# A change to a kernel

A Trainium2 kernel in raw Bass. Each change is traced through the code before it is run; then its result is given, and at the end why.

## The inputs

From the reference program:

~~~python
kernel_name = 'mk_audio_tower_d1_tok_audfeat512_r4_ed8c6d'
~~~

The reference program's inputs, by name, type and shape:

~~~text
x: float32 [64, 375, 128]
L0_tok_W_in: float32 [4, 128, 128]
L0_tok_b_in: float32 [4, 128]
L0_tok_W_out: float32 [4, 128, 128]
L0_tok_b_out: float32 [4, 128]
L0_tok_core_diag: float32 [5, 128]
L0_attn_Q: float32 [8, 128, 128]
L0_attn_V: float32 [8, 128, 16]
L0_ffn_gate_w: float32 [8, 128]
L0_ffn_w1: float32 [8, 512, 128]
L0_ffn_w2: float32 [8, 128, 512]
L0_ffn_w3: float32 [8, 512, 128]
L0_ffn_sw1: float32 [512, 128]
L0_ffn_sw2: float32 [128, 512]
~~~

## The kernel

This version passes the check below. Parts that the changes do not touch are left out, as marked.

~~~python
from contextlib import ExitStack
import concourse.bass as bass
from concourse import mybir
F32 = mybir.dt.float32
BF16 = mybir.dt.bfloat16
I32 = mybir.dt.int32
U32 = mybir.dt.uint32
ALU = mybir.AluOpType
ACT = mybir.ActivationFunctionType
AX = mybir.AxisListType
D = 128
BATCH = 64
FRAMES = 374
TOK = FRAMES // 2
PAIRS = BATCH // 2
HALF = 192
COLS = 2 * HALF
RT = COLS // 128
M1 = TOK - 128
# ... lines 20 to 26 stand in the diff
INNER = 512
# ... lines 28 to 34 stand in the diff
EPS = 1e-5
FIRST_FULL, LAST_FULL = 4, PAIRS - 4
BANKED = 4
LISTED = 8
SHARED_UP = ((PAIRS, 0), (PAIRS, 4), (PAIRS, 6), (PAIRS, 8), (PAIRS, 11), (PAIRS + 1, 2))
SHARED_DOWN = ((PAIRS, 4), (PAIRS, 7), (PAIRS, 9), (PAIRS + 1, 1), (PAIRS + 1, 5))
# ... lines 41 to 47 stand in the diff
def wait_apart(eng, sem, count, met):
    if not isinstance(count, int):
        count = eng.to_reg(count)
        eng.wait_ge(met, 1)
    wait(eng, sem, count)
def iterations(eng, step):
    for it in range(-2, FIRST_FULL):
# ... lines 55 to 59 left out
    for it in range(FIRST_FULL + 2 * turns, PAIRS + 2):
        step(it, it % 2)
def tiles(eng, step, ready=None):
    for t in range(LISTED):
        step(t, t, 0)
    if ready:
        ready()
    with eng.Fori(1, TILES // LISTED - 1) as turn:
        for n in range(LISTED):
            step(turn * LISTED + n, n, turn)
    for t in range((TILES // LISTED - 1) * LISTED, TILES):
        step(t, t % LISTED, t // LISTED)
def has(tile):
    return not isinstance(tile, int) or 0 <= tile < TILES
def runs(pair):
    return not isinstance(pair, int) or 0 <= pair < PAIRS
def tower(nc, xT, w_in, b_in, w_out, b_out, core, q_w, v_w, gate_w, w1, w3, w2, sw1, sw2, out):
    ctx = ExitStack()
    with ctx:
        def sb(name, shape, dt=F32):
            return ctx.enter_context(nc.sbuf_tensor(name, shape, dt))
        def sem(name):
            return ctx.enter_context(nc.semaphore(name))
# ... lines 83 to 95 left out
        sw1_sb = sb("sw1_sb", [128, INNER])
        sw2_sb = sb("sw2_sb", [128, INNER])
        ident = sb("ident", [128, 128])
        before = sb("before", [128, 128], BF16)
# ... lines 100 to 102 left out
        valid_hi = sb("valid_hi", [128, RT])
        valid = sb("valid", [128, RT])
        pad_far = sb("pad_far", [128, RT])
        xin = sb("xin", [128, 2, FRAMES])
        x_sq = sb("x_sq", [128, 2, FRAMES])
        xl = [sb(f"xl{i}", [128, 2, FRAMES]) for i in range(LAYERS)]
        sq = [sb(f"sq{i}", [128, 2, FRAMES]) for i in range(LAYERS)]
        z = [sb(f"z{i}", [128, 2, FRAMES]) for i in range(LAYERS + 1)]
        z_sum = sb("z_sum", [128, 2, FRAMES])
        pooled = sb("pooled", [128, COLS])
# ... lines 113 to 119 left out
        xnT = [sb(f"xnT{i}", [128, COLS]) for i in range(2)]
        QX = HEADS * COLS
# ... lines 122 to 125 left out
        prob = [wide[:, 2 * QX:2 * QX + 3 * COLS].rearrange("p (r n) -> p r n", r=3),
# ... lines 127 to 143 stand in the diff
        top_f = sb("top_f", [128, RT])
        is_top = sb("is_top", [128, RT, E])
        chosen = sb("chosen", [128, RT, E], BF16)
# ... lines 147 to 157 stand in the diff
        zero8 = sb("zero8", [1, E])
        list_start = sb("list_start", [1, E])
        count = sb("count", [1, E])
# ... lines 161 to 163 left out
        past_n = sb("past_n", [1, TILES, E])
        t_exp = sb("t_exp", [1, TILES])
# ... lines 166 to 182 stand in the diff
        pT0_ps, pT1_ps, pv_ps, d_ps = bank
        mix_ps, b_ps = side_ps[:, 0:512], side_ps[:, 512:1024]
        up_ps = (pT0_ps, pT1_ps, score_ps[:, 0:512], score_ps[:, 512:1024])
        y_ps = (d_ps, b_ps)
# ... lines 187 to 200 stand in the diff
            return a * 16 + u - (1 if isinstance(a, int) and a < 2 and u > 0 else 0)
        def last_pair(c):
            return isinstance(c, int) and c == PAIRS - 1
        def scores_in(c, n):
            ps = side_ps if last_pair(c) and n % 4 >= 2 else score_ps
            at = 512 * (n % 2)
            return ps[:, at:at + 2 * TOK].rearrange("p (t n) -> p t n", t=2)
        def scores_free(c, n):
# ... lines 209 to 240 stand in the diff
        def _(sp):
            sp.dma_start(w_in_sb[:, :, :], w_in).then_inc(s["mixer_weights"], 16)
            sp.dma_start(xin[:, :, :], xT[:, 0:2 * FRAMES].rearrange("p (a n) -> p a n", a=2)).then_inc(s["xin_loaded"], 16)
# ... lines 244 to 246 left out
            sp.dma_start(w2_sb[:, :], w2).then_inc(s["expert_weights"], 16)
# ... lines 248 to 270 stand in the diff
                if runs(a) and (not isinstance(nxt, int) or nxt < PAIRS):
                    wait(sp, s["mix_mm"], a * 16 + 2)
                    wait(sp, s["x_squared"], a * 2 + 2)
# ... lines 274 to 294 stand in the diff
                    sp.wait_ge(s["z0_act"], PAIRS * 2)
# ... lines 296 to 302 left out
            sp.wait_ge(s["score_mm"], PAIRS * STEPS)
            sp.wait_ge(s["pT_tr"], PAIRS * STEPS)
            for k in range(PAIRS):
                if 2 <= k < PAIRS - XS:
                    load_xs(k + XS)
                if k < 2 * E:
# ... lines 309 to 337 stand in the diff
                    allow_small_or_imprecise_dtypes=True)
            gp.iota(next_place[:, :], pattern=[[CAP, E]], base=0, channel_multiplier=0,
                    allow_small_or_imprecise_dtypes=True)
            gp.iota(list_start[:, :], pattern=[[CAP, E]], base=0, channel_multiplier=0,
                    allow_small_or_imprecise_dtypes=True)
            gp.iota(tile_no[:, :], pattern=[[1, TILES]], base=0, channel_multiplier=0,
                    allow_small_or_imprecise_dtypes=True).then_inc(s["gp_const"], 1)
            gp.wait_ge(s["gp_const"], 5)
            gp.affine_select(out=ident[:, :], in_=ident[:, :], compare_op=ALU.not_equal, fill=1.0,
                             base=0, pattern=[[-1, 128]], channel_multiplier=1).then_inc(s["gp_const"], 1)
            gp.affine_select(out=before[:, :], in_=before[:, :], compare_op=ALU.is_gt, fill=0.0,
# ... lines 349 to 357 stand in the diff
            def step(it, par):
                a, b, d, e = it + 2, it + 1, it - 1, it - 2
                for n in range(STEPS):
# ... lines 361 to 381 left out
                    if runs(a) and n in (5, 8, 9, 11):
                        k = (5, 8, 9, 11).index(n)
                        for h in range(2):
# ... lines 385 to 392 left out
                            left = z[1] if k == 0 else z_sum
                            right = z[0] if k == 2 else z[i + 1]
# ... lines 395 to 441 stand in the diff
            act.dma_start(core_sb[:, :], core).then_inc(s["core_loaded"], 16)
# ... lines 443 to 458 left out
            def step(it, par):
                a, b, c, d = it + 2, it + 1, it, it - 1
                for n in range(STEPS):
# ... lines 462 to 480 left out
                    if n == 6 and runs(b):
                        wait(act, s["xn_tr"], b + 1)
                        act.activation(xnT[1 - par][:, :], b_ps[:, 0:COLS], ACT.Copy).then_inc(s["xnT_ok"], 1)
                    if runs(c):
                        if m == 0:
                            wait(act, s["pT_tr"], (c * 4 + hp - 1) * 3)
# ... lines 487 to 493 stand in the diff
                        mixer_tanh(a, 4 * hp + 1 + m)
# ... lines 495 to 499 left out
                    if n == 10 and runs(b):
                        wait(act, s["h_out"], b + 1)
                        wait(act, s["h2_ok"], (b - 1) * 2)
                        act.activation(h_res[1 - par][:, :, :], h_raw[:, :, :], ACT.Copy).then_inc(s["h_kept"], 1)
            iterations(act, step)
            for k in range(PAIRS):
                if k >= 2:
# ... lines 507 to 515 stand in the diff
                if has(t):
                    w = act.value_load(tab_w[0:1, bass.ds(t, 1)], min_val=0, max_val=(E - 1) * INNER)
                    wait(act, s["up_mm"], (t - SLOTS) * 2 + 2)
                    act.activation(up_w[n % SLOTS][:, 0, :], w1_sb[:, bass.ds(w, INNER)], ACT.Copy)\
                       .then_inc(s["w1_ok"], 1)
# ... lines 521 to 534 left out
            xgT_copy(0, 0)
# ... lines 536 to 542 stand in the diff
        def _(dve):
            dve.memset(ones[:, :], 1.0)
# ... lines 545 to 556 stand in the diff
                for b in range(2):
# ... lines 558 to 560 left out
            for i in range(LAYERS):
# ... lines 562 to 574 stand in the diff
                for t in range(RT):
                    wait_apart(dve, s[stat], n * RT + t + 1, s["gp_const"])
                    dve.bn_aggr(mv[:, t, :], st[:, t, :]).then_inc(s[mean], 1)
            def merge(pair, g, p):
                tr = d_ps[:, 0:COLS].rearrange("p (n v) -> p n v", v=VW)
                wait(dve, s["oT_tr"], pair * 2 + g + 1)
                dve.reciprocal(rden[:, :], tr[:, :, HD]).then_inc(s["rden_ok"], 1)
                wait(dve, s["rden_ok"], pair * 2 + g + 1)
                dve.tensor_tensor(attn[:, :, :], tr[:, :, 0:HD],
                                  rden[:, :].rearrange("p (n o) -> p n o", o=1).to_broadcast([128, RT * 4, HD]),
                                  ALU.mult).then_inc(s["attn_ok"], 1)
# ... lines 586 to 593 stand in the diff
            def pool(b, h):
                wait(dve, s["z_added"], b * 8 + 6 + h + 1)
# ... lines 596 to 602 stand in the diff
                src = b_ps[:, 0:COLS].rearrange("p (b n) -> p b n", b=2)
                dve.tensor_copy(qx[p][:, j // 2, :, HALF * (j % 2):HALF * (j % 2) + HALF], src).then_inc(s["qx_ok"], 1)
            def weighted_copy(g):
                src = pv_ps[:, 0:COLS].rearrange("p (b n) -> p b n", b=2)
# ... lines 607 to 610 left out
            def choose(e):
# ... lines 612 to 618 left out
                dve.tensor_copy(top_f[:, :], top_i[:, :, 0]).then_inc(s["topf_ok"], 1)
                wait(dve, s["topf_ok"], e + 1)
# ... lines 621 to 624 left out
                wait(dve, s["istop_ok"], e + 1)
# ... lines 626 to 632 stand in the diff
                dve.tensor_tensor(place[:, :, :], rank,
                                  next_place[:, :].rearrange("p (o e) -> p o e", o=1).to_broadcast([128, RT, E]),
                                  ALU.add).then_inc(s["place_ok"], 1)
                wait(dve, s["place_ok"], e + 1)
                dve.tensor_tensor(next_place[:, :], next_place[:, :], d_ps[:, RT * E:RT * E + E],
                                  ALU.add).then_inc(s["next_ok"], 1)
                dve.tensor_tensor(place_of[:, :, :], place[:, :, :], chosen[:, :, :], ALU.mult)\
                   .then_inc(s["placeof_ok"], 1)
# ... lines 641 to 649 stand in the diff
                dve.tensor_copy(xv[p][:, :, :, 0:HD], heads[:, 0::2, :, :])
                for half in range(2):
                    x = dve.tensor_copy(xv_tail[p][64 * half:64 * half + 64, half, :, 0:HD],
                                        heads[64 * half:64 * half + 64, 1, :, :])
# ... lines 654 to 665 stand in the diff
                    hp, m = divmod(n, 3)
# ... lines 667 to 699 left out
                    if n == 4 and runs(b):
                        wait(dve, s["rstd1_ok"], b + 1)
                        for t in range(RT):
# ... lines 703 to 721 stand in the diff
# ... lines 722 to 724 left out
                    if n == 11 and runs(d):
                        wait(dve, s["xn2_tr"], d + 1)
                        wait(dve, s["xn2T_stored"], d * 16)
                        dve.tensor_copy(xn2T[:, :], d_ps[:, 0:COLS]).then_inc(s["xn2T_ok"], 1)
            iterations(dve, step)
            n = 0
            def done(ins):
                nonlocal n
                n += 1
# ... lines 734 to 739 stand in the diff
            done(dve.tensor_copy(ntile[:, :], ntile_i[:, :]))
            done(dve.tensor_tensor_scan(ends[:, :], ntile[:, :], zero8[:, :], 0.0, ALU.add, ALU.add))
            for lo, hi in ((0, LISTED), (LISTED, TILES)):
# ... lines 743 to 750 left out
                done(dve.tensor_reduce(t_exp[:, part], past[:, part, :], AX.X, ALU.add))
# ... lines 752 to 759 stand in the diff
            for k in range(len(ADDED) + 1, PAIRS - 1):
                add_shared(k)
            dve.wait_ge(s["up_weights"], 32 * E)
# ... lines 763 to 766 left out
                    dve.tensor_copy(up_w[n % SLOTS][:, 1, :], w3_sb[:, bass.ds(w, INNER)]).then_inc(s["w3_ok"], 1)
            def hidden(t, n):
# ... lines 769 to 776 left out
                wait(dve, s["down_mm"], t - 1)
                dve.scalar_tensor_tensor(hidT[n % 2][:, :], gate_u[:, :], 0.5, up_ps[2 + n % 2][:, :], ALU.mult, ALU.mult)\
                   .then_inc(s["hid_ok"], 1)
            def step2(t, n, turn):
                up_copy(t + 2, n + 2)
# ... lines 782 to 790 stand in the diff
# ... lines 791 to 794 left out
        def _(pe):
# ... lines 796 to 845 left out
            def scores_of(c, n, p):
# ... lines 847 to 855 left out
                for t in range(2):
                    half = t if m == 1 else m // 2
                    if m == 1:
# ... lines 859 to 865 stand in the diff
                wait(pe, s["pTB_ok"], (q * 4 + hp) * 2 + half - 1)
                probs_T(hp, half, 256 * half)
            def tails_T(q, hp):
                wait(pe, s["exp_ok"], q * STEPS + 3 * hp + 3)
                wait(pe, s["pTA_ok"], q * 4 + hp + 1)
# ... lines 871 to 910 left out
            def shared_up(k):
                if k == 0:
                    pe.wait_ge(s["shared_weights"], 32)
                    pe.wait_ge(s["exp_ok"], PAIRS * STEPS)
                pe.wait_ge(xs_in[k % XS], (k // XS + 1) * 16)
# ... lines 916 to 922 stand in the diff
                    pe.wait_ge(s["pTA_ok"], PAIRS * 4)
                    pe.wait_ge(s["pTB_ok"], PAIRS * 8)
                elif k >= 2:
# ... lines 926 to 937 stand in the diff
                a, b, c, d, e = it + 2, it + 1, it, it - 1, it - 2
                for n in range(STEPS):
                    hp, m = divmod(n, 3)
# ... lines 941 to 985 left out
# ... lines 986 to 992 stand in the diff
                            g = pe.matmul(d_ps[:, t * E:t * E + E], xn2T[:, t * 128:t * 128 + 128],
                                          gate_sb[:, :], start=True, stop=True)
                        g.then_inc(s["gate_mm"], 1)
# ... lines 996 to 1072 left out
    rows = r.results[0]["out_rows"].reshape(BATCH, HALF, D)
    return rows[:, :TOK, :]
~~~

## The check

Each version is built for the chip and then run in the instruction-level simulator with its race detector on. The run must end, and the outputs must be finite and agree with the reference within bounds. A version can fail by a data race, a semaphore race, a deadlock, NaN or inf, wrong values, a read of memory that it has not written, or a refusal by the build. The simulator fills memory that was never written with NaN and refuses most reads of bytes that still belong to an earlier tile.

## Change 1, to the kernel above

~~~diff
--- before.py
+++ after.py
@@ -20,7 +20,6 @@
 LAYERS = 4
 HEADS = 8
 STEPS = 12
-SECOND = 2 * 192 - TOK
 HD = 16
 VW = 32
 E = 8
@@ -28,7 +27,9 @@
 NC = INNER // 128
 TOKENS = BATCH * TOK
 CAP_TILES = -(-TOKENS // 128)
-CAP = CAP_TILES * 128
+REGION = CAP_TILES + 1
+CAP = REGION * 128
+IDW = D + 4
 TILES = (TOKENS + E * 127) // 128
 ROWS = PAIRS * COLS
 NO_ROW = 1 << 20
@@ -41,7 +42,8 @@
 ADDED = ((PAIRS, 5), (PAIRS, 8), (PAIRS + 1, 0), (PAIRS + 1, 3))
 SLOTS = 2
 XS = 4
-FIRST_IDS = PAIRS - 12
+BASES = 4
+FIRST_ROWS = PAIRS - 6
 def wait(eng, sem, count):
     if not (isinstance(count, int) and count <= 0):
         eng.wait_ge(sem, count)
@@ -127,17 +129,19 @@
                 sb("prob1", [128, 3, COLS])]
         w1_sb, w3_sb = wide[:, 0:E * INNER], wide[:, E * INNER:2 * E * INNER]
         pT0 = sb("pT0", [128, HEADS, 2, HALF])
+        pT0_flat = pT0[:, :, :, :].rearrange("p h b n -> p (h b n)")
         pT1 = sb("pT1", [128, HEADS, HALF])
         oT = sb("oT", [128, 2, COLS])
         rden = sb("rden", [128, RT * 4])
         attn = sb("attn", [128, RT * 4, HD])
-        rows = sb("rows", [128, RT, 2 * D])
+        rows = [sb(f"rows{i}", [128, RT, IDW + D]) for i in range(2)]
+        h2 = [r[:, :, IDW:IDW + D] for r in rows]
+        pad_row = sb("pad_row", [128, IDW])
         st2 = sb("st2", [128, RT, 6])
         mv2 = sb("mv2", [128, RT, 2])
         ve2 = sb("ve2", [128, RT])
         rstd2 = sb("rstd2", [128, RT])
-        xn2T_two = sb("xn2T", [128, 2, SECOND])
-        xn2T = xn2T_two[:, :, :].rearrange("p b n -> p (b n)")[:, 0:COLS]
+        xn2T = sb("xn2T", [128, COLS])
         logits = sb("logits", [128, RT, E])
         top = sb("top", [128, RT, 8])
         top_i = sb("top_i", [128, RT, 8], U32)
@@ -147,11 +151,12 @@
         place = sb("place", [128, RT, E])
         place_of = sb("place_of", [128, RT, E])
         place_f = sb("place_f", [128, RT])
-        place_i = sb("place_i", [128, RT], I32)
+        place_i = [sb(f"place_i{i}", [128, RT], I32) for i in range(2)]
+        place_all = sb("place_all", [128, PAIRS * RT], I32)
+        row_no = sb("row_no", [128, 1])
+        pad_place = sb("pad_place", [128, E], I32)
         next_place = sb("next_place", [128, E])
         ids_f = sb("ids_f", [128, RT])
-        ids = sb("ids", [128, RT], I32)
-        no_rows = sb("no_rows", [128, (E + 1) * CAP // 128], I32)
         count_i = sb("count_i", [1, E], I32)
         ntile_i = sb("ntile_i", [1, E], I32)
         ntile = sb("ntile", [1, E])
@@ -166,17 +171,21 @@
         t_skip = sb("t_skip", [1, TILES])
         t_row = sb("t_row", [1, TILES])
         t_row2 = sb("t_row2", [1, TILES])
+        t_row3 = sb("t_row3", [1, TILES])
         tab_row = sb("tab_row", [1, TILES], I32)
         tab_w = sb("tab_w", [1, TILES], I32)
-        tile_ids = [sb(f"tile_ids{i}", [128, 1], I32) for i in range(LISTED)]
-        got = [z[i][:, :, :].rearrange("p a n -> p (a n)")[:, 0:2 * D] for i in range(BANKED)]
+        tile_ids = [sb(f"tile_ids{i}", [128, 1], I32) for i in range(2)]
+        z_flat = [z[i][:, :, :].rearrange("p a n -> p (a n)") for i in range(LAYERS + 1)]
+        got = [z_flat[i][:, 0:IDW] for i in range(BANKED)]
+        y_base = [z_flat[i][:, IDW:IDW + D] for i in range(BANKED)]
         xgT = [xn[:, i, :] for i in range(2)]
         res = [h_raw[:, i, :] for i in range(2)]
         half_tanh, gate_u, *hidT = (
             m[:, :, :].rearrange("p a n -> p (a n)")[:, 0:INNER] for m in sq)
-        xs = [m[:, h, :] for m in (xin, x_sq) for h in range(2)]
-        base = [m[:, :, :].rearrange("p a n -> p (a n)")[:, 0:COLS].rearrange("p (t n) -> p t n", t=RT)
-                for m in (z[LAYERS], z_sum)]
+        xs = [m[:, :, :].rearrange("p a n -> p (a n)")[:, 0:COLS] for m in sq]
+        base = [m.rearrange("p (t n) -> p t n", t=RT)
+                for m in (z_flat[LAYERS][:, 0:COLS], z_sum[:, :, :].rearrange("p a n -> p (a n)")[:, 0:COLS],
+                          pooled[:, :], xnT[0][:, :])]
         bank = [ctx.enter_context(nc.psum_tensor(f"bank{i}", [128, 512], F32)) for i in range(4)]
         score_ps = ctx.enter_context(nc.psum_tensor("score_ps", [128, 1024], F32))
         side_ps = ctx.enter_context(nc.psum_tensor("side_ps", [128, 1024], F32))
@@ -187,14 +196,7 @@
         sh_ps = (score_ps[:, 0:512], score_ps[:, 512:1024], mix_ps, b_ps)
         ysh_ps = (pT0_ps, pT1_ps)
         def shared_of(k, c):
-            return xl[2 * (k % 2) + c // 2][:, c % 2, :]
-        def store_base(eng, k):
-            eng.wait_ge(s["base_ok"], k + 1)
-            for t, lo, hi, at in token_pieces():
-                eng.dma_start(row_store[k * COLS + at:k * COLS + at + hi - lo, D:2 * D], base[k % 2][lo:hi, t, :])\
-                   .then_inc(base_out[k % 2], 16)
-        def token_pieces():
-            return ((0, 0, 128, 0), (1, 0, M1, 128), (1, M1, 128, HALF), (2, 0, FRAMES - 256, HALF + 128 - M1))
+            return pT0_flat[:, (4 * (k % 2) + c) * COLS:(4 * (k % 2) + c + 1) * COLS]
         def mix_bank(a, u):
             return pT0_ps if isinstance(a, int) and a < 2 and u % 2 else mix_ps
         def mix_free(a, u):
@@ -209,32 +211,32 @@
             return c * STEPS + n - (3 if last_pair(c) and n >= 4 else 1)
         def probs_T_bank(n):
             return pT0_ps if n % 2 == 0 else pT1_ps
-        lists = nc.dram_tensor("lists", ((E + 1) * CAP, 1), I32, kind="Internal").ap()
-        row_store = nc.dram_tensor("row_store", (ROWS, 2 * D), F32, kind="Internal").ap()
-        xn2_store = nc.dram_tensor("xn2_store", (ROWS, D), F32, kind="Internal").ap()
-        xn2T_store = nc.dram_tensor("xn2T_store", (PAIRS * 128, FRAMES), F32, kind="Internal").ap()
+        sorted_rows = nc.dram_tensor("sorted_rows", (E * CAP + 128, IDW), F32, kind="Internal").ap()
+        sorted_y = nc.dram_tensor("sorted_y", (E * CAP + 128, D), F32, kind="Internal").ap()
+        h2_store = nc.dram_tensor("h2_store", (PAIRS * COLS, D), F32, kind="Internal").ap()
+        xn2T_store = nc.dram_tensor("xn2T_store", (PAIRS * 128, COLS), F32, kind="Internal").ap()
         s = {n: sem(n) for n in (
             "mixer_weights", "biases", "core_loaded", "attn_weights", "expert_weights", "shared_weights",
-            "filled", "lists_cleared",
+            "filled", "dummy_rows", "dummy_y",
             "gp_const", "dve_const", "core_ready",
             "xin_loaded", "x_squared", "mix_mm", "mix_act", "z0_act", "squared", "z_added", "pooled_ok",
             "hT_tr", "h_out", "stat1", "mean1", "var1_eps", "rstd1_ok", "xn_ok", "xn_tr", "xnT_ok",
             "qx_mm", "qx_ok", "xv_mm", "xv_ok", "h_kept",
             "score_mm", "max_ok", "exp_ok", "pT_tr", "pTA_ok", "pTB_ok", "pv_mm", "oT_ok", "oT_tr",
             "rden_ok", "attn_ok", "h2_ok", "stat2", "mean2", "var2_eps", "rstd2_ok", "xn2_ok",
-            "rows_stored", "xn2_tr", "xn2T_ok", "gate_mm", "logits_ok", "top_ok", "topi_ok", "topf_ok",
+            "xn2_tr", "xn2T_ok", "gate_mm", "logits_ok", "top_ok", "topi_ok", "topf_ok",
             "istop_ok", "chosen_ok", "rank_mm", "place_ok", "placeof_ok", "placef_ok", "placei_ok",
-            "next_ok", "ids_stepped", "ids_ok", "scattered",
+            "next_ok", "ids_stepped", "ids_ok", "place_kept", "pad_ok", "padded", "y_padded",
             "table_step", "table_ok",
-            "xn2_stored", "xn2T_stored", "up_weights", "sh_mm", "gelu_ok", "ysh_mm", "base_ok", "w1_ok", "w3_ok",
+            "h2_stored", "xn2T_stored", "up_weights", "sh_mm", "gelu_ok", "ysh_mm", "base_ok", "w1_ok", "w3_ok",
             "up_mm", "x_tr", "xgT_ok", "tanh_ok", "gate_ok", "hid_ok",
-            "down_mm", "res_ok")}
-        ids_in = [sem(f"ids_in{i}") for i in range(LISTED)]
+            "tile_ids_ok", "down_mm", "res_ok")}
         xs_in = [sem(f"xs_in{i}") for i in range(XS)]
-        base_in = [sem(f"base_in{i}") for i in range(2)]
-        base_out = [sem(f"base_out{i}") for i in range(2)]
+        base_in = [sem(f"base_in{i}") for i in range(BASES)]
+        scattered = [sem(f"scattered{i}") for i in range(2)]
+        y_scattered = [sem(f"y_scattered{i}") for i in range(BASES)]
         got_in = [sem(f"got_in{i}") for i in range(BANKED)]
-        base_got = [sem(f"base_got{i}") for i in range(BANKED)]
+        y_in = [sem(f"y_in{i}") for i in range(BANKED)]
         stored = [sem(f"stored{i}") for i in range(2)]
         block = ctx.enter_context(nc.Block())
         @block.sync
@@ -248,23 +250,25 @@
             sp.dma_start(sw1_sb[:, :], sw1).then_inc(s["shared_weights"], 16)
             sp.dma_start(sw2_sb[:, :], sw2).then_inc(s["shared_weights"], 16)
             sp.wait_ge(s["filled"], 1)
-            sp.dma_start(lists.rearrange("(p n) a -> p (n a)", p=128), no_rows[:, :]).then_inc(s["lists_cleared"], 16)
+            sp.dma_start(sorted_rows[E * CAP:E * CAP + 128, :], pad_row[:, :]).then_inc(s["dummy_rows"], 16)
+            sp.dma_start(sorted_y[E * CAP:E * CAP + 128, :], pad_row[:, 0:D]).then_inc(s["dummy_y"], 16)
             def load_xs(k):
                 if k >= XS:
                     sp.wait_ge(s["sh_mm"], (k - XS) * NC + NC)
                 sp.wait_ge(s["xn2T_stored"], (k + 1) * 16)
                 sp.dma_start(xs[k % XS], xn2T_store[k * 128:k * 128 + 128, :]).then_inc(xs_in[k % XS], 16)
-            def load_ids(t, n, turn):
-                wait(sp, stored[n % 2], ((turn - 1) * (LISTED // 2) + n // 2 + 1) * 16)
-                place_t = sp.value_load(tab_row[0:1, bass.ds(t, 1)], min_val=0, max_val=(E + 1) * CAP_TILES - 1)
-                sp.dma_start(tile_ids[n][:, :], lists[bass.ds(place_t * 128, 128), :]).then_inc(ids_in[n], 16)
             def load_base(k):
-                if k >= 2:
-                    sp.wait_ge(base_out[k % 2], k // 2 * 64)
-                sp.wait_ge(s["rows_stored"], (k + 1) * 80)
-                for t, lo, hi, at in token_pieces():
-                    sp.dma_start(base[k % 2][lo:hi, t, :], row_store[k * COLS + at:k * COLS + at + hi - lo, D:2 * D])\
-                      .then_inc(base_in[k % 2], 16)
+                if k >= BASES:
+                    sp.wait_ge(y_scattered[k % BASES], k // BASES * RT * 16)
+                sp.wait_ge(s["h2_stored"], (k + 1) * 16)
+                sp.dma_start(base[k % BASES], h2_store[k * COLS:(k + 1) * COLS, :].rearrange("(t p) x -> p t x", t=RT))\
+                  .then_inc(base_in[k % BASES], 16)
+            def load_rows(t, n):
+                place_t = sp.value_load(tab_row[0:1, bass.ds(t, 1)], min_val=0, max_val=E * REGION)
+                sp.dma_start(got[n % BANKED], sorted_rows[bass.ds(place_t * 128, 128), :]).then_inc(got_in[n % BANKED], 16)
+                return place_t
+            def load_y(place_t, n):
+                sp.dma_start(y_base[n % BANKED], sorted_y[bass.ds(place_t * 128, 128), :]).then_inc(y_in[n % BANKED], 16)
             def step(it, par):
                 a, d = it + 2, it - 1
                 nxt = a + 1
@@ -274,21 +278,18 @@
                     src = xT[:, bass.ds(nxt * (2 * FRAMES), 2 * FRAMES)]
                     sp.dma_start(xin[:, :, :], src.rearrange("p (a n) -> p a n", a=2)).then_inc(s["xin_loaded"], 16)
                 if isinstance(it, int) and it == PAIRS:
+                    sp.wait_ge(s["hT_tr"], PAIRS)
+                    sp.wait_ge(s["xv_mm"], PAIRS)
+                    sp.wait_ge(s["score_mm"], PAIRS * STEPS)
                     for k in range(2):
+                        load_base(k + 2)
                         load_xs(k + XS)
                 if runs(d):
-                    wait(sp, s["xn2_ok"], d * RT + RT)
-                    for t, lo, hi, at in ((0, 0, 128, 0), (1, 0, 64, 128), (1, 64, SECOND - 128, HALF + TOK),
-                                          (1, SECOND - 128, 128, HALF), (2, 0, 128, 256 - SECOND + HALF)):
-                        sp.dma_start(row_store[bass.ds(d * COLS + at, hi - lo), :], rows[lo:hi, t, :])\
-                          .then_inc(s["rows_stored"], 16)
-                        sp.dma_start(xn2_store[bass.ds(d * COLS + at, hi - lo), :], rows[lo:hi, t, 0:D])\
-                          .then_inc(s["xn2_stored"], 16)
-                    if isinstance(it, int) and it == PAIRS:
-                        load_base(2)
+                    wait(sp, s["h2_ok"], d * 2 + 2)
+                    sp.dma_start(h2_store[bass.ds(d * COLS, COLS), :].rearrange("(t p) x -> p t x", t=RT), h2[1 - par])\
+                      .then_inc(s["h2_stored"], 16)
                     wait(sp, s["xn2T_ok"], d + 1)
-                    sp.dma_start(xn2T_store[bass.ds(d * 128, 128), :].rearrange("p (b n) -> p b n", b=2),
-                                 xn2T_two[:, :, 0:TOK]).then_inc(s["xn2T_stored"], 16)
+                    sp.dma_start(xn2T_store[bass.ds(d * 128, 128), :], xn2T[:, :]).then_inc(s["xn2T_stored"], 16)
                 if isinstance(it, int) and it == PAIRS - 2:
                     sp.wait_ge(s["mix_mm"], PAIRS * 16)
                     sp.wait_ge(s["x_squared"], PAIRS * 2)
@@ -309,29 +310,38 @@
                     w_sb, w_up = (w1_sb, w1) if k % 2 == 0 else (w3_sb, w3)
                     part = slice(k // 2 * INNER, k // 2 * INNER + INNER)
                     sp.dma_start(w_sb[:, part], w_up[:, part]).then_inc(s["up_weights"], 16)
-                if 2 <= k < PAIRS - 1:
-                    load_base(k + 1)
-                if k == FIRST_IDS:
-                    sp.wait_ge(s["scattered"], 16 * PAIRS * RT)
+                if 2 <= k < PAIRS - 2:
+                    load_base(k + 2)
+                if k == FIRST_ROWS:
+                    sp.wait_ge(s["dummy_rows"], 16)
+                    sp.wait_ge(s["dummy_y"], 16)
+                    for par in range(2):
+                        sp.wait_ge(scattered[par], 8 * PAIRS * RT)
+                    sp.wait_ge(s["padded"], 16 * E)
                     sp.wait_ge(s["table_ok"], 4)
-                if FIRST_IDS <= k < FIRST_IDS + LISTED:
-                    load_ids(k - FIRST_IDS, k - FIRST_IDS, 0)
-            store_base(sp, PAIRS - 1)
-            def more_ids(t, n, turn):
-                if has(t + LISTED):
-                    load_ids(t + LISTED, n, turn + 1)
-            tiles(sp, more_ids)
+                    first = [load_rows(t, t) for t in range(BANKED)]
+            for slot in y_scattered:
+                sp.wait_ge(slot, 16 * PAIRS // BASES * RT)
+            sp.wait_ge(s["y_padded"], 16 * E)
+            for t in range(BANKED):
+                load_y(first[t], t)
+            def more_rows(t, n, turn):
+                if has(t + BANKED):
+                    wait(sp, s["tile_ids_ok"], t + 1)
+                    load_y(load_rows(t + BANKED, n), n)
+            tiles(sp, more_rows)
             for par in range(2):
                 sp.wait_ge(stored[par], 16 * ((TILES + 1 - par) // 2))
         @block.gpsimd
         def _(gp):
-            gp.memset(no_rows[:, :], NO_ROW).then_inc(s["filled"], 1)
+            gp.memset(pad_row[:, 0:D], 0.0)
+            gp.memset(pad_row[:, D:IDW], float(NO_ROW)).then_inc(s["filled"], 1)
             gp.memset(ident[:, :], 0.0).then_inc(s["gp_const"], 1)
             gp.memset(before[:, :], 1.0).then_inc(s["gp_const"], 1)
-            gp.memset(valid[:, 0:2], 1.0)
-            gp.memset(valid[:, 2:3], 0.0).then_inc(s["gp_const"], 1)
-            gp.memset(valid_hi[:, 0:2], 0.0)
-            gp.memset(valid_hi[:, 2:3], 1.0).then_inc(s["gp_const"], 1)
+            gp.memset(valid[:, :], 1.0).then_inc(s["gp_const"], 1)
+            gp.memset(valid_hi[:, :], 0.0).then_inc(s["gp_const"], 1)
+            gp.iota(row_no[:, :], pattern=[[0, 1]], base=0, channel_multiplier=1,
+                    allow_small_or_imprecise_dtypes=True)
             gp.iota(ids_f[:, :], pattern=[[128, RT]], base=0, channel_multiplier=1,
                     allow_small_or_imprecise_dtypes=True)
             gp.iota(expert_no[:, :], pattern=[[1, E]], base=0, channel_multiplier=0,
@@ -349,9 +359,11 @@
                              base=0, pattern=[[1, 128]], channel_multiplier=-1).then_inc(s["gp_const"], 1)
             gp.affine_select(out=valid[:, 1:2], in_=valid[:, 1:2], compare_op=ALU.is_ge, fill=0.0,
                              base=M1 - 1, pattern=[[0, 1]], channel_multiplier=-1)
+            gp.affine_select(out=valid[:, 2:3], in_=valid[:, 2:3], compare_op=ALU.is_ge, fill=0.0,
+                             base=HALF + TOK - 257, pattern=[[0, 1]], channel_multiplier=-1)
             gp.affine_select(out=valid_hi[:, 1:2], in_=valid_hi[:, 1:2], compare_op=ALU.is_gt, fill=1.0,
-                             base=SECOND - 128, pattern=[[0, 1]], channel_multiplier=-1).then_inc(s["gp_const"], 1)
-            gp.wait_ge(s["dve_const"], 4)
+                             base=HALF - 128, pattern=[[0, 1]], channel_multiplier=-1).then_inc(s["gp_const"], 1)
+            gp.wait_ge(s["dve_const"], 3)
             def square(a, i, h):
                 wait(gp, s["mix_act"], a * 16 + 4 * i + h + 1)
                 gp.tensor_tensor(sq[i][:, h, :], xl[i][:, h, :], xl[i][:, h, :], ALU.mult).then_inc(s["squared"], 1)
@@ -395,47 +407,45 @@
                             gp.tensor_tensor(z_sum[:, h, :], left[:, h, :], right[:, h, :], ALU.add)\
                               .then_inc(s["z_added"], 1)
                     if n == 7 and runs(e):
-                        wait_apart(gp, s["scattered"], e * RT * 16, s["filled"])
+                        wait_apart(gp, scattered[par], (e - par) * (RT * 8), s["filled"])
                         wait_apart(gp, s["ids_stepped"], e, s["filled"])
-                        gp.tensor_copy(ids[:, :], ids_f[:, :]).then_inc(s["ids_ok"], 1)
+                        gp.tensor_copy(rows[par][:, :, D], ids_f[:, :]).then_inc(s["ids_ok"], 1)
                         wait_apart(gp, s["ids_ok"], e + 1, s["filled"])
                         gp.tensor_scalar(ids_f[:, :], ids_f[:, :], float(COLS), None, ALU.add).then_inc(s["ids_stepped"], 1)
+                        wait_apart(gp, s["xn2_ok"], e * RT + RT, s["filled"])
                         wait_apart(gp, s["placei_ok"], e + 1, s["filled"])
-                        if isinstance(e, int) and e == 0:
-                            gp.wait_ge(s["lists_cleared"], 16)
                         for t in range(RT):
-                            gp.indirect_dma_start(lists, bass.IndirectOffsetOnAxis(ap=place_i[:, t:t + 1], axis=0),
-                                                  ids[:, t:t + 1], None, bounds_check=E * CAP - 1,
-                                                  oob_is_err=False).then_inc(s["scattered"], 16)
+                            gp.indirect_dma_start(sorted_rows,
+                                                  bass.IndirectOffsetOnAxis(ap=place_i[par][:, t:t + 1], axis=0),
+                                                  rows[par][:, t, 0:IDW], None, bounds_check=E * CAP - 1,
+                                                  oob_is_err=False).then_inc(scattered[par], 16)
             iterations(gp, step)
-            gp.wait_ge(s["rows_stored"], 80 * PAIRS)
-            def gather(t, n, turn):
-                if not has(t):
-                    return
-                wait_apart(gp, ids_in[n % LISTED], (turn + 1 + n // LISTED) * 16, s["filled"])
-                wait_apart(gp, s["res_ok"], t - BANKED + 1, s["filled"])
-                gp.indirect_dma_start(got[n % BANKED][:, :], None, row_store,
-                                      bass.IndirectOffsetOnAxis(ap=tile_ids[n % LISTED][:, :], axis=0),
-                                      bounds_check=ROWS - 1, oob_is_err=False).then_inc(got_in[n % BANKED], 16)
+            gp.wait_ge(s["pad_ok"], 1)
+            for e in range(E):
+                gp.indirect_dma_start(sorted_rows, bass.IndirectOffsetOnAxis(ap=pad_place[:, e:e + 1], axis=0),
+                                      pad_row[:, :], None, bounds_check=E * CAP - 1,
+                                      oob_is_err=False).then_inc(s["padded"], 16)
+            gp.wait_ge(s["place_kept"], PAIRS)
+            for k in range(PAIRS):
+                gp.wait_ge(s["base_ok"], k + 1)
+                for t in range(RT):
+                    gp.indirect_dma_start(sorted_y,
+                                          bass.IndirectOffsetOnAxis(ap=place_all[:, k * RT + t:k * RT + t + 1], axis=0),
+                                          base[k % BASES][:, t, :], None, bounds_check=E * CAP - 1,
+                                          oob_is_err=False).then_inc(y_scattered[k % BASES], 16)
+                if k < E:
+                    gp.indirect_dma_start(sorted_y, bass.IndirectOffsetOnAxis(ap=pad_place[:, k:k + 1], axis=0),
+                                          pad_row[:, 0:D], None, bounds_check=E * CAP - 1,
+                                          oob_is_err=False).then_inc(s["y_padded"], 16)
             def scatter(t, n, turn):
-                gather(t + BANKED, n + BANKED, turn)
+                wait_apart(gp, got_in[n % BANKED], (turn * (LISTED // BANKED) + n // BANKED + 1) * 16, s["filled"])
+                wait_apart(gp, stored[n % 2], (turn * (LISTED // 2) + n // 2) * 16, s["filled"])
                 wait_apart(gp, s["res_ok"], t + 1, s["filled"])
-                gp.indirect_dma_start(out, bass.IndirectOffsetOnAxis(ap=tile_ids[n][:, :], axis=0),
+                gp.tensor_copy(tile_ids[n % 2][:, :], got[n % BANKED][:, D:D + 1]).then_inc(s["tile_ids_ok"], 1)
+                wait_apart(gp, s["tile_ids_ok"], t + 1, s["filled"])
+                gp.indirect_dma_start(out, bass.IndirectOffsetOnAxis(ap=tile_ids[n % 2][:, :], axis=0),
                                       res[n % 2][:, :], None, bounds_check=ROWS - 1,
                                       oob_is_err=False).then_inc(stored[n % 2], 16)
-            def gather_first(t, src, cols, ready):
-                gp.indirect_dma_start(got[t][:, cols], None, src,
-                                      bass.IndirectOffsetOnAxis(ap=tile_ids[t][:, :], axis=0),
-                                      bounds_check=ROWS - 1, oob_is_err=False).then_inc(ready, 16)
-            gp.wait_ge(s["xn2_stored"], 80 * PAIRS)
-            for t in range(BANKED):
-                gp.wait_ge(ids_in[t], 16)
-                gather_first(t, xn2_store, slice(0, D), got_in[t])
-            for par in range(2):
-                gp.wait_ge(base_out[par], PAIRS // 2 * 64)
-            for t in range(BANKED):
-                gp.wait_ge(s["x_tr"], t + 1)
-                gather_first(t, row_store, slice(0, 2 * D), base_got[t])
             tiles(gp, scatter)
         @block.scalar
         def _(act):
@@ -487,7 +497,7 @@
                         wait(act, s["max_ok"], c * STEPS + n + 1)
                         for t in range(2):
                             row, half = (2, t) if m == 1 else (t, m // 2)
-                            e = act.activation(prob[hp % 2][:, row, half * SECOND:half * SECOND + TOK],
+                            e = act.activation(prob[hp % 2][:, row, half * HALF:half * HALF + TOK],
                                                scores_in(c, n)[:, t, :], ACT.Exp, bias=neg_max[:, n % 4, t:t + 1])
                         e.then_inc(s["exp_ok"], 1)
                     if runs(a) and m != 2:
@@ -507,9 +517,7 @@
                     act.wait_ge(s["ysh_mm"], k - 1)
                 for c in range(NC):
                     act.wait_ge(s["sh_mm"], k * NC + c + 1)
-                    act.activation(shared_of(k, c), sh_ps[c][:, 0:FRAMES], ACT.Gelu).then_inc(s["gelu_ok"], 1)
-                if 1 <= k < PAIRS - 1:
-                    store_base(act, k - 1)
+                    act.activation(shared_of(k, c), sh_ps[c][:, 0:COLS], ACT.Gelu).then_inc(s["gelu_ok"], 1)
             act.wait_ge(s["up_weights"], 32 * E)
             act.wait_ge(s["table_ok"], 4)
             def up_copy(t, n):
@@ -536,7 +544,6 @@
             up_copy(0, 0)
             xgT_copy(1, 1)
             up_copy(1, 1)
-            store_base(act, PAIRS - 2)
             activate(0, 0)
             tiles(act, step2)
         @block.vector
@@ -545,12 +552,15 @@
             dve.memset(minus_half[:, :], -0.5)
             dve.memset(zero8[:, :], 0.0)
             dve.memset(pooled[:, :], 0.0)
+            for r in rows:
+                dve.memset(r[:, :, D:IDW], 0.0)
             for p in range(2):
                 dve.memset(xv[p][:, :, :, 0:HD], 0.0)
                 dve.memset(xv[p][:, :, :, HD:HD + 1], 1.0)
                 dve.memset(xv[p][:, :, :, HD + 1:VW], 0.0)
                 dve.memset(xv_tail[p][:, :, :, :], 0.0)
-                dve.memset(prob[p][:, :, TOK:SECOND], 0.0)
+                dve.memset(prob[p][:, :, TOK:HALF], 0.0)
+                dve.memset(prob[p][:, :, HALF + TOK:COLS], 0.0)
             dve.memset(rden[:, :], 0.0).then_inc(s["dve_const"], 1)
             dve.wait_ge(s["dve_const"], 1)
             for p in range(2):
@@ -562,13 +572,11 @@
                 w = dve.tensor_scalar(w_out_c[:, i, :], w_out_sb[:, i, :], core_abs[:, i + 1:i + 2], None, ALU.mult)
             w.then_inc(s["core_ready"], 1)
             dve.wait_ge(s["gp_const"], 8)
-            dve.scalar_tensor_tensor(ids_f[:, :], valid_hi[:, :], float(HALF - SECOND), ids_f[:, :], ALU.mult, ALU.add)\
-               .then_inc(s["dve_const"], 1)
             dve.tensor_tensor(valid[:, :], valid[:, :], valid_hi[:, :], ALU.add).then_inc(s["dve_const"], 1)
-            dve.wait_ge(s["dve_const"], 3)
+            dve.wait_ge(s["dve_const"], 2)
             dve.tensor_scalar(pad_far[:, :], valid[:, :], -float(NO_ROW), float(NO_ROW), ALU.mult, ALU.add)\
                .then_inc(s["dve_const"], 1)
-            dve.wait_ge(s["dve_const"], 4)
+            dve.wait_ge(s["dve_const"], 3)
             def layernorm(src, st, mv, stat, mean, n):
                 for t in range(RT):
                     dve.bn_stats(st[:, t, :], src[t]).then_inc(s[stat], 1)
@@ -586,8 +594,8 @@
                 wait(dve, s["attn_ok"], pair * 2 + g + 1)
                 wait(dve, s["h_kept"], pair + 1)
                 if g == 0:
-                    wait(dve, s["rows_stored"], pair * 80)
-                dve.tensor_tensor(rows[:, :, D + 64 * g:D + 64 * g + 64],
+                    wait(dve, s["h2_stored"], (pair - 1) * 16)
+                dve.tensor_tensor(h2[p][:, :, 64 * g:64 * g + 64],
                                   h_res[p][:, :, 64 * g:64 * g + 64],
                                   attn[:, :, :].rearrange("p (t h) v -> p t (h v)", t=RT),
                                   ALU.add).then_inc(s["h2_ok"], 1)
@@ -596,7 +604,7 @@
                 if h == 0:
                     wait(dve, s["hT_tr"], b)
                 pairs = z_sum[:, h, :].rearrange("p (n two) -> p n two", two=2)
-                dve.tensor_tensor(pooled[:, h * SECOND:h * SECOND + TOK], pairs[:, :, 0], pairs[:, :, 1],
+                dve.tensor_tensor(pooled[:, h * HALF:h * HALF + TOK], pairs[:, :, 0], pairs[:, :, 1],
                                   ALU.add).then_inc(s["pooled_ok"], 1)
             def qx_copy(b, j, p):
                 wait(dve, s["qx_mm"], b * 8 + j + 1)
@@ -626,7 +634,7 @@
                 dve.tensor_tensor(chosen[:, :, :], is_top[:, :, :],
                                   valid[:, :].rearrange("p (t o) -> p t o", o=1).to_broadcast([128, RT, E]),
                                   ALU.mult).then_inc(s["chosen_ok"], 1)
-            def place_rows(e):
+            def place_rows(e, par):
                 wait(dve, s["rank_mm"], e + 1)
                 rank = d_ps[:, 0:RT * E].rearrange("p (t e) -> p t e", t=RT)
                 wait(dve, s["next_ok"], e)
@@ -641,9 +649,11 @@
                 wait(dve, s["placeof_ok"], e + 1)
                 dve.tensor_reduce(place_f[:, :], place_of[:, :, :], AX.X, ALU.add).then_inc(s["placef_ok"], 1)
                 wait(dve, s["placef_ok"], e + 1)
-                wait(dve, s["scattered"], e * RT * 16)
-                dve.tensor_tensor(place_i[:, :], place_f[:, :], pad_far[:, :], ALU.add)\
+                wait(dve, scattered[par], (e - par) * (RT * 8))
+                dve.tensor_tensor(place_i[par][:, :], place_f[:, :], pad_far[:, :], ALU.add)\
                    .then_inc(s["placei_ok"], 1)
+                dve.tensor_tensor(place_all[:, bass.ds(e * RT, RT)], place_f[:, :], pad_far[:, :], ALU.add)\
+                   .then_inc(s["place_kept"], 1)
             def values_copy(c, p):
                 wait(dve, s["xv_mm"], c + 1)
                 heads = b_ps[:, 0:384].rearrange("p (c h v) -> p c h v", c=3, h=HEADS)
@@ -654,12 +664,10 @@
                 x.then_inc(s["xv_ok"], 1)
             def add_shared(k):
                 y = ysh_ps[k % 2]
-                dve.wait_ge(base_in[k % 2], (k // 2 + 1) * 64)
+                dve.wait_ge(base_in[k % BASES], (k // BASES + 1) * 16)
                 dve.wait_ge(s["ysh_mm"], k + 1)
-                dve.tensor_tensor(base[k % 2][:, 0:2, :], base[k % 2][:, 0:2, :],
-                                  y[:, 0:256].rearrange("p (t n) -> p t n", t=2), ALU.add)
-                dve.tensor_tensor(base[k % 2][0:FRAMES - 256, 2, :], base[k % 2][0:FRAMES - 256, 2, :],
-                                  y[0:FRAMES - 256, 256:384], ALU.add).then_inc(s["base_ok"], 1)
+                dve.tensor_tensor(base[k % BASES], base[k % BASES],
+                                  y[:, 0:COLS].rearrange("p (t n) -> p t n", t=RT), ALU.add).then_inc(s["base_ok"], 1)
             def step(it, par):
                 b, c, d, e = it + 1, it, it - 1, it - 2
                 for n in range(STEPS):
@@ -703,19 +711,19 @@
                             dve.tensor_scalar(xn[:, t, :], h_raw[:, t, :], mv1[:, t, 0:1], rstd1[:, t:t + 1],
                                               ALU.subtract, ALU.mult).then_inc(s["xn_ok"], 1)
                     if n == 5 and runs(e):
-                        place_rows(e)
+                        place_rows(e, par)
                     if n >= 6 and runs(b):
                         qx_copy(b, n - 6 + (n > 9), 1 - par)
                     if n == 7 and runs(d):
                         merge(d, 1, 1 - par)
                     if n == 7 and runs(d):
                         wait(dve, s["h2_ok"], d * 2 + 2)
-                        layernorm([rows[:, t, D:2 * D] for t in range(RT)], st2, mv2, "stat2", "mean2", d)
+                        layernorm([h2[1 - par][:, t, :] for t in range(RT)], st2, mv2, "stat2", "mean2", d)
                     if n == 9 and runs(d):
                         wait(dve, s["rstd2_ok"], d + 1)
-                        wait(dve, s["xn2_stored"], d * 80)
+                        wait(dve, scattered[1 - par], (d - 1 + par) * (RT * 8))
                         for t in range(RT):
-                            dve.tensor_scalar(rows[:, t, 0:D], rows[:, t, D:2 * D], mv2[:, t, 0:1],
+                            dve.tensor_scalar(rows[1 - par][:, t, 0:D], h2[1 - par][:, t, :], mv2[:, t, 0:1],
                                               rstd2[:, t:t + 1], ALU.subtract, ALU.mult).then_inc(s["xn2_ok"], 1)
                     if n == 9 and runs(b):
                         qx_copy(b, 4, 1 - par)
@@ -734,6 +742,8 @@
                 ins.then_inc(s["table_step"], 1)
                 dve.wait_ge(s["table_step"], n)
             dve.wait_ge(s["next_ok"], PAIRS)
+            dve.tensor_tensor(pad_place[:, :], next_place[:, :], row_no[:, :].to_broadcast([128, E]), ALU.add)\
+               .then_inc(s["pad_ok"], 1)
             done(dve.tensor_tensor(count[:, :], next_place[0:1, :], list_start[:, :], ALU.subtract))
             done(dve.tensor_scalar(count_i[:, :], count[:, :], 127.0, None, ALU.add))
             done(dve.tensor_scalar(ntile_i[:, :], count_i[:, :], 7, None, ALU.arith_shift_right))
@@ -752,8 +762,9 @@
                 done(dve.tensor_tensor(past_n[:, part, :], past[:, part, :], over_tiles(ntile[:, :]), ALU.mult))
                 done(dve.tensor_reduce(t_skip[:, part], past_n[:, part, :], AX.X, ALU.add))
                 done(dve.tensor_tensor(t_row[:, part], tile_no[:, part], t_skip[:, part], ALU.subtract))
-                done(dve.tensor_scalar(t_row2[:, part], t_exp[:, part], float(CAP_TILES), None, ALU.mult))
-                dve.tensor_tensor(tab_row[:, part], t_row2[:, part], t_row[:, part], ALU.add)\
+                done(dve.tensor_scalar(t_row2[:, part], t_exp[:, part], float(REGION), None, ALU.mult))
+                done(dve.tensor_tensor(t_row3[:, part], t_row2[:, part], t_row[:, part], ALU.add))
+                dve.tensor_scalar(tab_row[:, part], t_row3[:, part], float(E * REGION), None, ALU.min)\
                    .then_inc(s["table_ok"], 1)
                 dve.tensor_scalar(tab_w[:, part], t_exp[:, part], float(E - 1), float(INNER), ALU.min, ALU.mult)\
                    .then_inc(s["table_ok"], 1)
@@ -782,9 +793,8 @@
                 hidden(t + 1, n + 1)
                 wait(dve, stored[n % 2], (turn * (LISTED // 2) + n // 2) * 16)
                 wait(dve, s["down_mm"], t + 1)
-                if isinstance(t, int) and t < BANKED:
-                    dve.wait_ge(base_got[t], 16)
-                dve.tensor_tensor(res[n % 2][:, :], got[n % BANKED][:, D:2 * D], y_ps[n % 2][:, 0:D], ALU.add)\
+                wait(dve, y_in[n % BANKED], (turn * (LISTED // BANKED) + n // BANKED + 1) * 16)
+                dve.tensor_tensor(res[n % 2][:, :], y_base[n % BANKED], y_ps[n % 2][:, 0:D], ALU.add)\
                    .then_inc(s["res_ok"], 1)
             up_copy(0, 0)
             up_copy(1, 1)
@@ -859,7 +869,7 @@
                         q = qx[p][:, hp, half, 128:256]
                     else:
                         q = qx[p][:, hp, half, 256 * t:256 * t + 128]
-                    v = pe.matmul(out[:, t, :], q, xnT[p][:, half * SECOND:half * SECOND + TOK], start=True, stop=True)
+                    v = pe.matmul(out[:, t, :], q, xnT[p][:, half * HALF:half * HALF + TOK], start=True, stop=True)
                 v.then_inc(s["score_mm"], 1)
             def main_T(q, hp, half):
                 wait(pe, s["exp_ok"], q * STEPS + 3 * hp + 2 + half)
@@ -916,7 +926,7 @@
                 for c in range(NC):
                     if k > 0:
                         pe.wait_ge(s["gelu_ok"], (k - 1) * NC + c + 1)
-                    pe.matmul(sh_ps[c][:, 0:FRAMES], sw1_sb[:, c * 128:c * 128 + 128], xs[k % XS],
+                    pe.matmul(sh_ps[c][:, 0:COLS], sw1_sb[:, c * 128:c * 128 + 128], xs[k % XS],
                               start=True, stop=True).then_inc(s["sh_mm"], 1)
             def shared_down(k):
                 if k == 0:
@@ -926,12 +936,11 @@
                     pe.wait_ge(s["base_ok"], k - 1)
                 y = ysh_ps[k % 2]
                 for t in range(RT):
-                    count = min(128, FRAMES - 128 * t)
                     for c in range(NC):
                         if t == 0:
                             pe.wait_ge(s["gelu_ok"], k * NC + c + 1)
-                        m = pe.matmul(y[0:count, t * 128:t * 128 + 128],
-                                      shared_of(k, c)[:, t * 128:t * 128 + count],
+                        m = pe.matmul(y[:, t * 128:t * 128 + 128],
+                                      shared_of(k, c)[:, t * 128:t * 128 + 128],
                                       sw2_sb[:, c * 128:c * 128 + 128], start=(c == 0), stop=(c == NC - 1))
                 m.then_inc(s["ysh_mm"], 1)
             def step(it, par):
@@ -986,7 +995,7 @@
                     if n == 10 and runs(d):
                         wait(pe, s["xn2_ok"], d * RT + RT)
                         three_transposes(lambda t: d_ps[:, t * 128:t * 128 + 128],
-                                         lambda t: rows[:, t, 0:D], s["xn2_tr"])
+                                         lambda t: rows[1 - par][:, t, 0:D], s["xn2_tr"])
                     if n == 0 and runs(e):
                         wait(pe, s["xn2T_ok"], e + 1)
                         for t in range(RT):
~~~

### Trace

1. The diff in order.
- Constants: `SECOND` goes; `REGION`, `CAP`, `IDW = 132`, `BASES = 4` and `FIRST_ROWS` come in.
- SBUF: `rows` becomes two buffers of `[128, RT, IDW + D]`, with `h2` a view of each. `place_i` becomes two, and `place_all`, `row_no`, `pad_row`, `pad_place` are new. `xs` moves to `sq`, `shared_of` to `pT0_flat`, and `base` to four buffers.
- DRAM: `sorted_rows`, `sorted_y` and `h2_store` replace the lists and the row store.
- Semaphores: `scattered[2]`, `y_scattered[4]` and `y_in[4]` are per slot; `h2_stored` is one semaphore.
- SP, GpSimd, ACT, DVE and PE change loads, scatters, token layout (second half at 192 instead of 197) and full 384-column shared matmuls.

2. Token layout. Half 0 occupies 0..186 and half 1 occupies 192..378. `valid[:,1]` keeps p <= 58, that is row 186. `valid_hi[:,1]` fills 1 where 64-p > 0 fails, that is p >= 64, row 192. `valid[:,2]` keeps p <= 192+187-257 = 122, row 378. `ids_f` is 128t+p, and the host reshape to `(BATCH, HALF, D)` takes the same rows. These agree.

3. Attention padding. Exp writes `half * HALF` to `+ TOK`; columns 187..191 and 379..383 are memset to zero. The tail block 128..255 holds half 0 on partitions 0..58 and half 1 on 64..127, matching the 64-partition copies of `xv_tail`. Pad columns of `pooled` stay zero from the first memset, so `xn2T` is finite and fully written. No NaN source appears here.

4. Constants' counts. `gp_const`: four memsets, the last iota makes 5, and three selects make 8, which DVE waits for. `dve_const`: rden 1, valid 2, pad_far 3; GpSimd waits 3. The lost increment was removed from both sides.

5. Sorted lists. `pad_place` covers 128 rows from each expert's end. `REGION` has one tile more than any list needs, so the 128 pads stay inside the region. An unused tile is clamped to `E * REGION`, whose rows `dummy_rows` and `dummy_y` fill; the waits at `FIRST_ROWS` cover them. A pad id is 2^20, beyond `ROWS - 1`, so its output is dropped. Columns 129..131 of `rows` are memset by DVE. Every byte loaded into `got` has a writer.

6. Scatter slots. At pair e=4, par=0, the wait is 4*8*3 = 96: pairs 0 and 2, three DMAs of 16 each. At e=5, par=1, it is also 96: pairs 1 and 3. Each waits for everything issued on its own semaphore. The wait before xn2 at d=5 (par=0 there) uses `scattered[1]` with (5-1)*24 = 96, the same. These are exact.

7. Output phase. `y_scattered[k % 4]` is waited in `load_base(4)` at 48, the three scatters of base 0. `load_y` follows `tile_ids_ok` t+1, itself after `res_ok` t+1, so `y_base` has been read. `stored[n % 2]` guards `tile_ids[n % 2]`. The `y_in` value for t=4 is 32, and only one load per slot is in flight.

8. `h2_stored`. SP issues `h2_store[...] <- h2[1 - par]` with `.then_inc(s["h2_stored"], 16)` once per pair, after `h2_ok` reaches d*2+2. The overwrite guard in `merge` is `wait(dve, s["h2_stored"], (pair - 1) * 16)`. For pair 2 the wait is 16, meant as store 0; for pair 3, 32, meant as stores 0 and 1; for pair 31, 480. Can the later store contribute? Store 1 is issued after merge(1,1), and merge(1,0) skips its wait because the count is 0. Both stores 0 and 1 may be in flight when merge(2,0) waits for 16. The old form waited `pair * 80`, everything issued.

9. Does another wait order the two stores? SP waits on `h2_ok` and `xn2T_ok` between them, both from compute. DVE does wait `xn2T_stored` d*16 before writing `xn2T`; that tells of the transposed store, a different DMA issued after the h2 store. The Trainium skill's DMA page says an engine's increment is strongly ordered behind its earlier writes, which might save the data on the chip, since both DMAs spread over 16 engines. It also says that two DMAs in flight sharing one semaphore let a wait be met by the other's increments, and that one semaphore is needed per in-flight slot. The wait of 16 therefore has two increment sources, 0 and 1, with no wait on `h2_stored` separating them. The same holds for `load_base(30)` waiting 31*16 beside store 31.

10. `shared_of` on `pT0_flat`. ACT's first Gelu waits `sh_mm`; the last pair's PV matmuls read `pT0`. Whether ACT is ordered after those reads stays open. `shared_down(0)` waits for PSUM copies and for `gelu_ok`. Eight slices of 384 fill 3072 columns exactly.

11. Reused loads. `base[2]` and `base[3]` are `pooled` and `xnT[0]`; SP waits `hT_tr`, `xv_mm` and `score_mm` in full first. The hidden initial loads of `xs` into `sq` cannot be checked. `half_tanh` and `hidT` on `sq` come after all Gelus, hence after all `sh_mm`.

12. Weighing. Layout, padding and slot counts close. What remains is the single `h2_stored` semaphore with two stores in flight and a wait for only the older, met first at merge(2,0), and behind it a possible `pT0` race. The forecast is a semaphore race, with doubt about whether the checker treats same-queue stores as ordered.

Verdict before the run: it fails with a semaphore race (chance of passing: 42 in 100).

### Result

The version passed the check.

## Why change 1 passed

A near version failed with a semaphore race:

~~~text
SemaphoreRace: SP (I-246) waits for semaphore $172 y_scattered >= 48, which can be met by Pool (I-2017) (incremented it to 16), Pool (I-2020) (incremented it to 32), Pool (I-2023) (incremented it to 48) and also by Pool (I-2047) (incremented it to 160), Pool (I-2050) (incremented it to 176), Pool (I-2053) (incremented it to 192): on hardware the wait may pass after either.
~~~

From that version to this one (the hunks that bear on the fault; 7 others are left out):

~~~diff
--- before.py
+++ after.py
@@ -227,5 +227,5 @@
             "xn2_tr", "xn2T_ok", "gate_mm", "logits_ok", "top_ok", "topi_ok", "topf_ok",
             "istop_ok", "chosen_ok", "rank_mm", "place_ok", "placeof_ok", "placef_ok", "placei_ok",
-            "next_ok", "ids_stepped", "ids_ok", "scattered", "place_kept", "pad_ok", "padded", "y_scattered",
+            "next_ok", "ids_stepped", "ids_ok", "place_kept", "pad_ok", "padded", "y_padded",
             "table_step", "table_ok",
             "h2_stored", "xn2T_stored", "up_weights", "sh_mm", "gelu_ok", "ysh_mm", "base_ok", "w1_ok", "w3_ok",
@@ -234,4 +234,6 @@
         xs_in = [sem(f"xs_in{i}") for i in range(XS)]
         base_in = [sem(f"base_in{i}") for i in range(BASES)]
+        scattered = [sem(f"scattered{i}") for i in range(2)]
+        y_scattered = [sem(f"y_scattered{i}") for i in range(BASES)]
         got_in = [sem(f"got_in{i}") for i in range(BANKED)]
         y_in = [sem(f"y_in{i}") for i in range(BANKED)]
@@ -258,5 +260,5 @@
             def load_base(k):
                 if k >= BASES:
-                    sp.wait_ge(s["y_scattered"], (k - BASES + 1) * RT * 16)
+                    sp.wait_ge(y_scattered[k % BASES], k // BASES * RT * 16)
                 sp.wait_ge(s["h2_stored"], (k + 1) * 16)
                 sp.dma_start(base[k % BASES], h2_store[k * COLS:(k + 1) * COLS, :].rearrange("(t p) x -> p t x", t=RT))\
@@ -314,9 +316,12 @@
                     sp.wait_ge(s["dummy_rows"], 16)
                     sp.wait_ge(s["dummy_y"], 16)
-                    sp.wait_ge(s["scattered"], 16 * PAIRS * RT)
+                    for par in range(2):
+                        sp.wait_ge(scattered[par], 8 * PAIRS * RT)
                     sp.wait_ge(s["padded"], 16 * E)
                     sp.wait_ge(s["table_ok"], 4)
                     first = [load_rows(t, t) for t in range(BANKED)]
-            sp.wait_ge(s["y_scattered"], 16 * PAIRS * RT)
+            for slot in y_scattered:
+                sp.wait_ge(slot, 16 * PAIRS // BASES * RT)
+            sp.wait_ge(s["y_padded"], 16 * E)
             for t in range(BANKED):
                 load_y(first[t], t)
@@ -428,5 +433,9 @@
                                           bass.IndirectOffsetOnAxis(ap=place_all[:, k * RT + t:k * RT + t + 1], axis=0),
                                           base[k % BASES][:, t, :], None, bounds_check=E * CAP - 1,
-                                          oob_is_err=False).then_inc(s["y_scattered"], 16)
+                                          oob_is_err=False).then_inc(y_scattered[k % BASES], 16)
+                if k < E:
+                    gp.indirect_dma_start(sorted_y, bass.IndirectOffsetOnAxis(ap=pad_place[:, k:k + 1], axis=0),
+                                          pad_row[:, 0:D], None, bounds_check=E * CAP - 1,
+                                          oob_is_err=False).then_inc(s["y_padded"], 16)
             def scatter(t, n, turn):
                 wait_apart(gp, got_in[n % BANKED], (turn * (LISTED // BANKED) + n // BANKED + 1) * 16, s["filled"])
~~~

The near version counted the output scatters of all four base slots on one `y_scattered`. When SP reached the wait for 48 in `load_base(4)`, bases 0 to 3 could all be scattering. The message lists increments to 16, 32 and 48 and also to 160, 176 and 192, likely the scatters of pairs 0 and 3.

The passing version uses `y_scattered[k % BASES]` and waits `k // BASES * RT * 16`, which is 48 for k = 4. Pair 4 cannot add to slot 0 early: its scatter needs `base_ok` 5, then `base_in[0]` at 32, from a load issued after that wait. `scattered[par]` is closed the same way: pair e waits for the slot's full earlier count before issuing. The rule here is the message's.

`h2_stored` stays a single semaphore. Before `merge(2, 0)`, DVE has waited `xn2T_stored` at 16. That store follows h2 store 0 on SP, and both have 128 partitions outermost, so k = 16. The Trainium skill's DMA page says an increment lands only after every earlier write of its engine, across queues. Store 0 has therefore landed. That the checker accepts it for this reason is likely; its rule is not printed. The chip was not run.

The trace in hindsight. Steps 8 and 9 went wrong. Step 8 said stores 0 and 1 "may be in flight" at `merge(2, 0)`. Step 9 found `wait(dve, s["xn2T_stored"], d * 16)` and set it aside as "a different DMA", although its next sentence cited the strongly ordered increment and granted that it might save the data. Step 12 rested its forecast of a semaphore race on these two steps.

Running the counts closes it. At d = 1, n = 11 DVE waits for 16, and `xn2T` store 1 needs the later `xn2T_ok`, so only store 0 can supply that 16. At pair 3 the two counts are 32 and 32, and generally (pair - 1) * 16 on both. The skill's warning about a shared semaphore is for DMAs in flight together, and here store 0 has landed before the wait.

Step 9's second case is false too. `load_xs(31)`, issued at k = 27, waits `xn2T_stored` at 512 before `load_base(30)` at k = 28, so store 31 has landed as well. The `pT0` doubt of step 10 was left open and no fault showed in the run.

To carry over. When a completion wait covers all but the newest of several DMAs on one semaphore, check whether the waiter has already seen the full count of a later DMA from the same queue on the same 16 engines. If nothing gives that order, and nothing orders the uncounted increments after the wait or after the counted ones, as with the four base slots of the near version, look for one semaphore per slot.
